# A change to a kernel

A Trainium2 kernel in raw Bass. Each change is traced through the code before it is run; then its result is given, and at the end why.

## The inputs

From the reference program:

~~~python
kernel_name = 'mk_decoder_preln_d2_seqx_r8_f8f5ca'
~~~

The reference program's inputs, by name, type and shape:

~~~text
x: float32 [8, 256, 256]
ctx_2048: float32 [8, 64, 256]
mask_BxS2_ff1: float32 [8, 64]
mask_BxS2_bk0: bool [8, 64]
L0_attn_w_qkv: float32 [256, 6144]
L0_attn_w_o: float32 [2048, 256]
L0_xattn_Wq: float32 [256, 256]
L0_xattn_bq: float32 [256]
L0_xattn_Wk: float32 [256, 256]
L0_xattn_bk: float32 [256]
L0_xattn_Wv: float32 [256, 256]
L0_xattn_bv: float32 [256]
L0_xattn_Wqf: float32 [64, 16]
L0_xattn_Wkf: float32 [64, 16]
L0_xattn_Wo: float32 [256, 256]
L0_xattn_bo: float32 [256]
L0_ffn_weight1: bfloat16 [704, 256]
L0_ffn_weight2: bfloat16 [704, 256]
L0_ffn_weight3: bfloat16 [256, 704]
L1_xattn_norm_w: float32 [256]
L1_xattn_wq: float32 [256, 256]
L1_xattn_wk: float32 [256, 256]
L1_xattn_wv: float32 [256, 256]
L1_xattn_wo: float32 [256, 256]
L1_xattn_wg: float32 [256, 256]
L1_ffn_c_fc: float32 [256, 1024]
L1_ffn_c_proj: float32 [256, 1024]
~~~

## The kernel

This version passes the check below. Parts that the changes do not touch are left out, as marked.

~~~python
from contextlib import ExitStack
import numpy as np
import concourse.bass as bass
from concourse import mybir
F32 = mybir.dt.float32
F16 = mybir.dt.float16
BF16 = mybir.dt.bfloat16
I32 = mybir.dt.int32
ALU = mybir.AluOpType
ACT = mybir.ActivationFunctionType
AX = mybir.AxisListType
RMAX = bass.bass_isa.ReduceOp.max
RADD = bass.bass_isa.ReduceOp.add
P = 128
B, S, D = 8, 256, 256
KT = D // P
ST = S // P
NT = B * ST
H, DH = 16, 128
M = 64
XH, XD = 16, 16
FD = 64
FF = 704
FFT = (FF + P - 1) // P
RB = 88
FR = FF // RB
F2 = 1024
F2T = F2 // P
SPLIT_TOP = 64.0
# ... lines 30 to 33 left out
NP = 4
# ... lines 35 to 54 left out
def attention_part(nc, g, block):
# ... lines 56 to 59 left out
    TP = NT // NP
    NPAIR = 2 * S
    FIRST, BODY = 11, 2 * NP
    ROUNDS = (STEPS - FIRST) // BODY
    EXP_TOP = 2.0 ** -4
    levels, starts = nf4_steps()
    BLK = 64
    SUPER = 32
# ... lines 68 to 74 left out
    BLOCKS = (W3 + KT * FF) // BLK
    CHUNK = -(-BLOCKS // ROUNDS)
# ... lines 77 to 91 left out
    stats = sb("ln_stats", [P, NT, 6])
    mv = sb("ln_mean_var", [P, NT, 2])
    rstd = sb("ln_rstd", [P, NT])
# ... lines 95 to 105 left out
    ctxt = sb("ctx_t", [P, KT, B * M])
    wk0 = sb("wk0_t", [P, KT, D])
    wv0 = sb("wv0_t", [P, KT, D])
    wk1 = sb("wk1_t", [P, KT, D])
# ... lines 110 to 113 left out
    keep0 = sb("keep0", [P, NP])
    k0t = sb("k0_t", [P, KT, B * M])
    vaug = sb("v_aug", [P, NP, 2, XH, XD + 1])
    maski = sb("mask_words", [P, B * M], I32)
    shared = g.shared
    kp = shared[:, :, :].rearrange("p a n -> p (a n)").rearrange("p (b k n) -> p b k n", b=NP, k=KT)
    tf = [shared[:, n, :] for n in range(2)]
# ... lines 121 to 128 left out
    kv_parts = [[t[:, :, 0:XD] for t in kv_heads], [t[:, :, XD:XD + 1] for t in kv_heads]]
    table = sb("nf4_table", [P, COLS], BF16)
    s1t = sb("nf4_s1_by_column", [P, BLOCKS], BF16)
# ... lines 132 to 147 left out
    rep = sb("nf4_rep", [RB, 3, SUPER], BF16)
    divide = sb("nf4_divide", [P, ROUNDS * CHUNK])
    repeat = sb("nf4_repeat", [P, ROUNDS * CHUNK], BF16)
# ... lines 151 to 154 left out
    bank = [g.PS[:, b, :] for b in range(8)]
    half2 = lambda ap: ap.rearrange("p (t n) -> p t n", t=2)
    qk_ps = bank[0:2]
    sc_ps = [half2(b) for b in bank[2:4]]
    sc_both = g.PS[:, 2:4, :].rearrange("p b (t n) -> p (b t) n", t=ST)
    xm_ps = [half2(b) for b in bank[4:6]]
    m_ps = bank[6]
    cs_ps = bank[7]
    w_loaded = [sem("w_loaded0"), sem("w_loaded1")]
    x_loaded = [sem(f"x_loaded{p}") for p in range(NP)]
# ... lines 165 to 185 left out
    mlo_ready = sem("mlo_ready")
# ... lines 187 to 196 left out
    cs_full = sem("colsum_full")
    csraw_ready = sem("csraw_ready")
# ... lines 199 to 202 left out
    first_loads, second_loads, loads = sem("context_and_wk0_loaded"), sem("wv0_loaded"), sem("context_loads")
    k0_full, k0_ready = sem("k0_full"), sem("k0_ready")
    v0_full, vaug_ready = sem("v0_full"), sem("vaug_ready")
    k1_full, k1_ready = sem("k1_full"), sem("k1_ready")
    v1_full, v1_ready = sem("v1_full"), sem("v1_ready")
    kp_full, kp_ready = sem("kp_full"), sem("kp_ready")
    kv_full, kv_ready = sem("kv_full"), sem("kv_ready")
    cleared = sem("cleared")
    mask_ready = sem("mask_ready")
    loads_n = sem("nf4_loads")
    nf = sem("nf4_scale_step")
    block_max_ready = sem("nf4_block_max_ready")
# ... lines 215 to 217 left out
    rep_out, rep_in = sem("nf4_rep_out"), sem("nf4_rep_in")
    divide_ready = sem("nf4_divide_ready")
    lv = sem("nf4_level_step")
    wt_full, wt_ready = sem("wt_full"), sem("wt_ready")
    loads_t = sem("ternary_loads")
# ... lines 223 to 227 left out
    NF_REP = 12
    LOADS = 4
    class Step:
        def __init__(self, i, c):
            self.i, self.c = i, c % BODY
            self.u, self.p, self.par = self.c // NP, self.c % NP, self.c % 2
    def run(eng, step):
        for i in range(FIRST):
            step(i, i, i // NP, i // NP // 2 + 1, None)
        with eng.Fori(0, ROUNDS) as r:
            base = eng.snap(r * BODY)
            hbase = eng.snap(r * 2)
            for k in range(FIRST, FIRST + BODY):
                step(base + k, k, hbase + k // NP, r + (k // NP // 2 + 1), r)
        for i in range(FIRST + ROUNDS * BODY, STEPS + 2):
            step(i, i, i // NP, i // NP // 2 + 1, None)
    def known(i):
        return isinstance(i, int)
    def runs(i, back):
        return not known(i) or 0 <= i - back < STEPS
    def preps(i, c, k, ahead=1):
# ... lines 249 to 254 stand in the diff
    w_q = g.dram["wqkv_d"].rearrange("(k p) (s h e) -> s h p k e", p=P, s=3, e=DH)
    w_vt = g.dram["wqkvt_d"].rearrange("(s h e) d -> s h e d", s=3, e=DH)
    w_o = g.dram["w_o_d"].rearrange("(h e) d -> h e d", e=DH)
    spread = lambda slot, q, s: g.cross[slot, 0:q * s].rearrange("(q s) -> q s", s=s)
    gathered = lambda slot, q, s: g.cross[slot, 0:q * s].partition_broadcast(q)
    @block.sync
    def _(sp):
        def load_head(h, u):
            for s in range(2):
                src = w_q[s, h] if known(h) else w_q[s, bass.ds(h, 1)].squeeze(0)
                sp.dma_start(wst[:, u, s, :].rearrange("p (k e) -> p k e", k=KT), src).then_inc(w_loaded[u], 16)
            src = w_vt[2, h] if known(h) else w_vt[2, bass.ds(h, 1)].squeeze(0)
            sp.dma_start(wst[:, u, 2, :], src).then_inc(w_loaded[u], 16)
            src = w_o[h] if known(h) else w_o[bass.ds(h, 1)].squeeze(0)
# ... lines 269 to 275 left out
        def absmax_to_all(u, number):
            sp.wait_ge(amax_ready, number)
            sp.dma_start(spread(u, P, 4), amax[:, u, :]).then_inc(amax_out, 16)
            sp.wait_ge(amax_out, number * 16)
            sp.dma_start(arows[:, u].rearrange("p q s -> p (q s)"), gathered(u, P, 4)).then_inc(amax_in, 16)
        load_x(0)
        load_head(0, 0)
        for t, a in ((ctxt, "ctx_t"), (wk0, "wk0_d")):
            sp.dma_start(t[:, :, :], view(g.dram[a])).then_inc(first_loads, 16)
        sp.dma_start(bk0[:, :], g.dram["bk0_d"]).then_inc(first_loads, 16)
        sp.dma_start(wv0[:, :, :], view(g.dram["wv0_d"])).then_inc(second_loads, 16)
        sp.dma_start(bv0[:, :], g.dram["bv0_d"].partition_broadcast(P)).then_inc(second_loads, 16)
        load_x(1)
        for t, a in ((wk1, "wk1_d"), (wv1, "wv1_d")):
            sp.dma_start(t[:, :, :], view(g.dram[a])).then_inc(loads, 16)
        sp.dma_start(bdk[:, :], g.dram["bdk_d"]).then_inc(loads, 16)
        sp.dma_start(keep0[:, :], g.dram["keep0_d"]).then_inc(loads, 16)
        load_x(2)
        load_x(3)
        for n, a in enumerate(("w1_d", "w2_d")):
            sp.dma_start(table[:, n * FULL * D:(n + 1) * FULL * D].rearrange("p (j d) -> p j d", d=D),
                         g.dram[a][0:FULL * P, :].rearrange("(j p) d -> p j d", p=P)).then_inc(loads_n, 16)
            sp.dma_start(table[n * HALF:(n + 1) * HALF, WTAIL:WTAIL + D], g.dram[a][FULL * P:FF, :]).then_inc(loads_n, 16)
        sp.dma_start(table[:, W3:W3 + KT * FF].rearrange("p (k n) -> p k n", k=KT),
                     view(g.dram["w3_d"])).then_inc(loads_n, 16)
        load_head(1, 1)
        sp.dma_start(maski[:, :], g.dram["mask1_d"].partition_broadcast(P)).then_inc(mask_loaded, 16)
# ... lines 303 to 308 stand in the diff
                at = n * FULL * QB
                places.append((t[:, at:at + FULL * QB].rearrange("p (j q) -> p j q", q=QB),
                               flat[n, 0:FULL * P * QB].rearrange("(j p q) -> p j q", p=P, q=QB)))
                places.append((t[n * HALF:(n + 1) * HALF, 2 * FULL * QB:2 * FULL * QB + QB],
                               flat[n, FULL * P * QB:NBLK].rearrange("(p q) -> p q", q=QB)))
            at = (2 * FULL + 1) * QB
            places.append((t[:, at:at + KT * R3].rearrange("p (k j) -> p k j", k=KT),
                           flat[2, :].rearrange("(k p j) -> p k j", p=P, j=R3)))
            return places
        by_super = lambda flat: flat.rearrange("n (r c) -> r n c", r=RB)
        sp.wait_ge(block_max_ready, 3)
        for mine, flat in by_column(s1t, g.scratch[0]):
# ... lines 321 to 347 stand in the diff
        sp.dma_start(lin_rows[:, :, :].rearrange("p q s -> p (q s)"), gathered(5, P, 5)).then_inc(lin_max_in, 16)
        absmax_to_all(1, 4)
        load_prepared(4, 0)
        for dst, src in g.small_loads:
            sp.dma_start(dst, src).then_inc(late_loads, 16)
        with sp.Fori(2, H // 2 - 1) as r:
            for u in range(2):
                absmax_to_all(u, r * 2 + (u + 1))
                load_prepared(r * 2 + (u + 1), 1 - u)
        absmax_to_all(0, H - 1)
        load_prepared(H - 1, 1)
        absmax_to_all(1, H)
        sp.wait_ge(late_loads, 16 * len(g.small_loads))
    @block.gpsimd
    def _(pool):
# ... lines 363 to 365 left out
        for n, m in enumerate((g.ident, g.identb, g.identh)):
# ... lines 367 to 372 left out
        nc.gpsimd.memset(vaug[:, :, :, :, :], 0.0).then_inc(cleared, 1)
        nc.gpsimd.memset(smax[:, :], 0.0).then_inc(cleared, 1)
        pool.wait_ge(consts_ready, 1)
        def rstd_of(p):
            tiles = slice(TP * p, TP * (p + 1))
# ... lines 378 to 380 left out
        nc.gpsimd.memset(g.v1[:, :, :, :, :], 0.0).then_inc(cleared, 1)
        nc.gpsimd.memset(g.kv0[:, :, :, :], 0.0).then_inc(cleared, 1)
        for p in range(1, NP):
# ... lines 384 to 406 left out
    def _(act):
        def split_hi(u, h, a):
            for s in (2 * a, 2 * a + 1):
                last = nc.scalar.activation(wst[:, u, s, :], wst[:, u, s, :], ACT.Copy, scale=wsc[:, u, s:s + 1])
            last.then_inc(wscaled, 1)
            act.wait_ge(wscaled, h * 2 + (1 + a))
            nc.scalar.activation(whi[:, u, 2 * a:2 * a + 2], wst[:, u, 2 * a:2 * a + 2], ACT.Copy).then_inc(whi_ready, 1)
        def value_out_hi(u):
            nc.scalar.activation(mhi[:, u].rearrange("p k d -> p (k d)"), m_ps, ACT.Copy,
                                 scale=1.0 / SPLIT_TOP).then_inc(mhi_ready, 1)
        def token_half(t):
            act.wait_ge(xnt_full, t + 1)
            nc.scalar.activation(xnh[:, :, t * P:(t + 1) * P],
                                 qk_ps[t % 2][:, 0:KT * P].rearrange("p (k n) -> p k n", k=KT),
                                 ACT.Copy).then_inc(xnh_ready, 1)
# ... lines 422 to 425 left out
        act.wait_ge(amax_out, 16)
        act.dma_start(arows[:, 0].rearrange("p q s -> p (q s)"), gathered(0, P, 4)).then_inc(amax_in, 16)
        act.wait_ge(first_loads, 48)
        for m in range(KT):
            act.wait_ge(k0_full, m + 1)
# ... lines 431 to 439 stand in the diff
                rows, cols = slice(a * FD, (a + 1) * FD), slice(a * (XD + 1), (a + 1) * (XD + 1))
                for b in range(2):
                    for e in range(2):
                        last = nc.scalar.activation(
                            g.kv0[rows, 2 * q + b, 4 * e:4 * e + 4, cols],
                            bank[4 + e][rows, 0:4 * 2 * 34].rearrange("p (j b c) -> p j b c", j=4, b=2)[:, :, b, cols],
                            ACT.Copy)
            last.then_inc(kv_ready, 1)
        for t in range(NT):
            if t + TP < NT:
# ... lines 450 to 464 stand in the diff
                split_hi(0, 0, t // 2)
        key_values(NP - 1)
        act.wait_ge(m_full, 1)
# ... lines 468 to 473 stand in the diff
                    nc.scalar.activation(qk[:, st.par, s, :], qk_ps[s], ACT.Copy).then_inc(qk_ready, 1)
            if later_head(i, c, 1):
                act.wait_ge(m_full, h + 1)
                value_out_hi(st.u)
            if preps(i, c, 2):
# ... lines 479 to 482 left out
            if runs(i, 1):
# ... lines 484 to 487 left out
                nc.scalar.activation(nbias[:, :], nmax[:, :], ACT.Copy, bias=float(np.log(EXP_TOP)),
                                     scale=unscale[:, s1_.u, 0:1]).then_inc(nbias_ready, 1)
                act.wait_ge(nbias_ready, i)
                for t in range(TP):
                    last = nc.scalar.activation(prob[:, s1_.par, t, :], sc_ps[t // ST][:, t % ST, :], ACT.Exp,
                                                bias=nbias[:, t:t + 1], scale=unscale[:, s1_.u, 0:1],
                                                accum_out=rowsum[:, s1_.par, t:t + 1])
                last.then_inc(exp_ready, 1)
            if known(i) and i == KV_HI:
                act.wait_ge(lin_step, 9)
                for n, (kv, hi, _) in enumerate(kv_parts):
                    nc.scalar.activation(hi, kv, ACT.Copy, scale=g.lin_scale[:, 1 + n:2 + n]).then_inc(kv_halves, 1)
            for n in range(2):
                if known(i) and i == ROUNDING[n]:
                    act.wait_ge(tern, 2)
                    nc.scalar.activation(tf[n], tf[n], ACT.Copy, bias=ROUND, scale=trec[:, n:n + 1]).then_inc(tround, 1)
                if known(i) and i == ROUNDING[n] + 2:
                    act.wait_ge(tclamp, n + 1)
                    nc.scalar.activation((g.t1, g.t2)[n][:, :, :].rearrange("p a b -> p (a b)"), tf[n], ACT.Copy,
                                         bias=-ROUND).then_inc(tdone, 1)
        run(act, step)
        for w in range(4):
            act.wait_ge(wt_full, w + 1)
            nc.scalar.activation(g.w12t[:, w // KT, w % KT, :], bank[w % 2].bitcast(BF16)[:, 0:FF],
                                 ACT.Copy).then_inc(wt_ready, 1)
        for q in range(2):
            act.wait_ge(wt_full, 5 + q)
            for k in range(3 * q, 3 * q + 3):
                rows = min(P, FF - k * P)
                last = nc.scalar.activation(g.w3t[0:rows, k, :],
                                            bank[2 + q].bitcast(BF16)[0:rows, k % 3 * D:(k % 3 + 1) * D], ACT.Copy)
            last.then_inc(wt_ready, 1)
    @block.vector
    def _(dve):
# ... lines 522 to 535 left out
        def scales(u, h):
# ... lines 537 to 542 left out
            nc.vector.reciprocal(wsc[:, u, :], amall[:, u, :]).then_inc(recip_ready, 1)
# ... lines 544 to 548 left out
            nc.vector.tensor_scalar(unscale[:, u, 0:1], unscale[:, u, 0:1],
                                    float(DH) ** -0.5 / SPLIT_TOP ** 2, None, ALU.mult).then_inc(unscale_ready, 1)
            nc.vector.tensor_scalar(unscale[:, u, 1:2], unscale[:, u, 1:2], 1.0 / SPLIT_TOP, None,
                                    ALU.mult).then_inc(unscale_ready, 1)
        def value_out_lo(u):
            nc.vector.scalar_tensor_tensor(out=mlo[:, u].rearrange("p k d -> p (k d)"), in0=m_ps,
                                           scalar=1.0 / SPLIT_TOP, in1=mhi[:, u].rearrange("p k d -> p (k d)"),
                                           op0=ALU.mult, op1=ALU.subtract).then_inc(mlo_ready, 1)
        def context_values():
            dve.wait_ge(second_loads, 32)
            dve.wait_ge(cleared, 1)
            dve.wait_ge(v0_full, NP)
            for a in range(2):
                rows = slice(a * M, (a + 1) * M)
                nc.vector.memset(vaug[rows, :, a, :, XD:XD + 1], 1.0).then_inc(vaug_ready, 1)
                for p in range(NP):
                    nc.vector.tensor_tensor(vaug[rows, p, a, :, 0:XD],
                                            bank[4 + p // 2][rows, p % 2 * D:(p % 2 + 1) * D].rearrange("p (h e) -> p h e", e=XD),
                                            bv0[rows, :].rearrange("p (h e) -> p h e", e=XD), ALU.add).then_inc(vaug_ready, 1)
# ... lines 568 to 580 left out
        def chain(instruction):
            count[0] += 1
            instruction.then_inc(nf, 1)
        def after_chain():
            dve.wait_ge(nf, count[0])
        def block_max(n):
            a, z = n * BLOCKS // 3, (n + 1) * BLOCKS // 3
            nc.vector.tensor_reduce(s1t[:, a:z], table[:, a * BLK:z * BLK].rearrange("p (b w) -> p b w", w=BLK), AX.X,
                                    ALU.max, apply_absolute_value=True).then_inc(block_max_ready, 1)
# ... lines 590 to 607 left out
        for t in range(NT):
            if t in (1, 5):
                statistics(2 + t // 4)
            if t + TP < NT:
                xn_lo(t + TP)
            if t + TP + 2 < NT:
                normalise(t + TP + 2)
            if t % 2 == 0:
                if t == 0:
                    dve.wait_ge(loads, 16 * LOADS)
                n = t // 2
# ... lines 619 to 631 stand in the diff
            wide = lambda t: t[:, :].unsqueeze(2).broadcast_to([RB, 3, SUPER])
            dve.wait_ge(nsum_in, 32)
            nc.vector.tensor_reduce(sboth[:, :], mrows[:, :, :].rearrange("p q s -> p s q"), AX.X,
                                    ALU.max).then_inc(smax_ready, 1)
            chain(nc.vector.tensor_reduce(sall[:, :], srows[:, :, :].rearrange("p q s -> p s q"), AX.X, ALU.add))
            after_chain()
# ... lines 638 to 643 left out
            chain(nc.vector.reciprocal(rec3[:, :], cabs[:, :]))
# ... lines 645 to 647 left out
            chain(nc.vector.reciprocal(rqf[:, :], qf[:, :]))
# ... lines 649 to 657 left out
            chain(nc.vector.tensor_tensor(rep[:, :, :], qs[:, :, :], wide(mean), ALU.add))
            assert count[0] == NF_REP, count
        def level_part(r, k):
            cols = table[:, bass.ds(r * (CHUNK * BLK), CHUNK * BLK)]
            by_block = lambda ap: ap.rearrange("p (b w) -> p b w", w=BLK)
            scale = lambda t: t[:, bass.ds(r * CHUNK, CHUNK)].unsqueeze(2).broadcast_to([P, CHUNK, BLK])
# ... lines 664 to 666 left out
            if k == 0:
                nc.vector.tensor_tensor(by_block(cols), by_block(cols), scale(divide), ALU.mult).then_inc(lv, 1)
# ... lines 669 to 681 left out
            else:
# ... lines 683 to 689 left out
                nc.vector.tensor_tensor(by_block(cols), by_block(pos[:, :]), scale(repeat), ALU.mult).then_inc(lv, 1)
        def linear_scales():
# ... lines 692 to 698 left out
            nc.vector.scalar_tensor_tensor(out=top(0, 1), in0=top(0, 1), scalar=float(D), in1=top(2, 3), op0=ALU.mult,
                                           op1=ALU.add).then_inc(lin_step, 1)
            dve.wait_ge(lin_step, 3)
            nc.vector.scalar_tensor_tensor(out=top(2, 3), in0=top(0, 1), scalar=float(XD), in1=top(1, 2), op0=ALU.mult,
                                           op1=ALU.mult).then_inc(lin_step, 1)
            dve.wait_ge(lin_step, 4)
            nc.vector.reciprocal(lin_rec[:, :], top(2, 5)).then_inc(lin_step, 1)
# ... lines 706 to 713 left out
        def step(i, c, h, nth, r):
            st, s1_, s2 = Step(i, c), Step(i, c - 1), Step(i, c - 2)
            un = (st.u + 1) % 2
            if runs(i, 2):
                dve.wait_ge(exp_ready, i - 1)
                nc.vector.reciprocal(rrow[:, s2.par, :], rowsum[:, s2.par, :]).then_inc(rrh_ready, 1)
                with nc.allow_low_precision("the half that the other half corrects"):
                    nc.vector.reciprocal(rhl[:, s2.par, :, 0], rowsum[:, s2.par, :]).then_inc(rrh_ready, 1)
# ... lines 722 to 732 left out
            if known(i) and i == 0:
# ... lines 734 to 737 left out
            if runs(i, 2):
                dve.wait_ge(cs_full, i - 1)
                halves = cs_ps[:, 0:2 * TP].rearrange("p (t a) -> p t a", a=2)
# ... lines 741 to 745 left out
                if not known(i) or i >= 3:
                    dve.wait_ge(x_added, i - 2)
                dve.wait_ge(csum_ready, i - 1)
            if runs(i, 2):
                for t in range(TP):
                    if t % ST == 0:
                        dve.wait_ge(xm_full, (i - 2) * 2 + t // ST + 1)
                    last = nc.vector.scalar_tensor_tensor(
                        out=g.X[:, TP * s2.p + t, :], in0=xm_ps[t // ST][:, t % ST, :], scalar=csum[:, t:t + 1],
                        in1=g.X[:, TP * s2.p + t, :], op0=ALU.mult, op1=ALU.add)
# ... lines 756 to 764 stand in the diff
                dve.wait_ge(divide_ready, 1)
            for n in range(2):
                if i == SUM_ABS[n]:
                    dve.wait_ge(loads_t, 32)
                    nc.vector.tensor_reduce(tsum[:, n:n + 1], tf[n], AX.X, ALU.add,
                                            apply_absolute_value=True).then_inc(tsum_ready, 1)
                if i == ROUNDING[n] + 1:
                    dve.wait_ge(tround, n + 1)
                    nc.vector.tensor_scalar(tf[n], tf[n], ROUND - 1.0, ROUND + 1.0, ALU.max, ALU.min).then_inc(tclamp, 1)
            if i == LIN_MAX:
                dve.wait_ge(early_loaded, 16 * len(g.early_loads))
                for n, w in enumerate((g.wq0[:, :, :].rearrange("p k n -> p (k n)"), g.bdq[:, :], g.bq0[:, :])):
                    nc.vector.tensor_reduce(lin_max[:, n:n + 1], w, AX.X, ALU.max,
                                            apply_absolute_value=True).then_inc(lin_max_ready, 1)
            if i == KV_MAX:
                dve.wait_ge(kv_ready, NP)
                for n, (kv, _, _) in enumerate(kv_parts):
# ... lines 782 to 785 left out
            if i == KV_HI + 1:
                dve.wait_ge(kv_halves, 2)
                for n, (kv, hi, lo) in enumerate(kv_parts):
                    nc.vector.scalar_tensor_tensor(out=lo, in0=kv, scalar=g.lin_scale[:, 1 + n:2 + n], in1=hi,
                                                   op0=ALU.mult, op1=ALU.subtract)
            if i == TERNARY:
# ... lines 792 to 798 left out
                nc.vector.reciprocal(trec[:, :], g.tscale[:, :]).then_inc(tern, 1)
                nc.vector.tensor_scalar(g.tscale255[:, :], g.tscale[:, 1:2], 1.0 / 255.0, None, ALU.mult)
                dve.wait_ge(mask_loaded, 16)
                nc.vector.tensor_copy(g.maskf[:, :, :], maski[:, :].rearrange("p (b m) -> p b m", m=M)).then_inc(mask_ready, 1)
# ... lines 803 to 812 left out
                nc.vector.reciprocal(sprod[:, :], g.unhidden[:, :]).then_inc(hidden, 1)
# ... lines 814 to 818 left out
    def _(pe):
        def keys(out, w, done):
            for m in range(KT):
                for k in range(KT):
                    last = nc.tensor.matmul(out[m], w[:, k, m * P:(m + 1) * P], ctxt[:, k, :], start=k == 0, stop=k == KT - 1)
                last.then_inc(done, 1)
# ... lines 825 to 828 left out
            for k in range(KT):
                last = nc.tensor.transpose(qk_ps[t % 2][:, k * P:(k + 1) * P], xn[:, t % 2, k * P:(k + 1) * P],
                                           g.ident[:, :])
            last.then_inc(xnt_full, 1)
        def key_features(n):
            if n >= 2:
# ... lines 835 to 848 stand in the diff
        def key_values(p):
            pe.wait_ge(kp_ready, 2 * p + 2)
            if p >= 1:
                pe.wait_ge(kv_ready, p)
            for j in range(XH // 2):
                last = nc.tensor.matmul(bank[4 + j // 4][:, j % 4 * 68:(j % 4 + 1) * 68],
# ... lines 855 to 862 left out
        keys(bank[2:4], wk0, k0_full)
        transpose_tokens(2)
        transpose_tokens(3)
        pe.wait_ge(second_loads, 32)
        for p in range(NP):
            for k in range(KT):
                last = nc.tensor.matmul(bank[4 + p // 2][:, p % 2 * D:(p % 2 + 1) * D], ctxt[:, k, p * P:(p + 1) * P],
# ... lines 870 to 879 stand in the diff
            if t % 4 == 0 and t > 0:
                if t == 4:
                    pe.wait_ge(vaug_ready, 2 * (NP + 1))
# ... lines 883 to 890 stand in the diff
                last = pair_matmuls(nc, m_ps[:, k * D:(k + 1) * D],
                                    (whi[:, u, 2, k * P:(k + 1) * P], wlo[:, u, 2, k * P:(k + 1) * P]),
# ... lines 893 to 904 stand in the diff
                cols = slice(NPAIR * st.p, NPAIR * (st.p + 1))
                for s in range(2):
                    if not known(i) or i >= 1:
                        pe.wait_ge(qk_ready, i * 2 - 1 + s)
                    for k in range(KT):
                        ws = slice(k * DH, (k + 1) * DH)
# ... lines 911 to 913 left out
            if runs(i, 1):
                pe.wait_ge(qk_ready, i * 2)
                if not known(i) or i >= 2:
                    pe.wait_ge(exp_ready, i - 1)
                for b in range(2):
                    for t in range(ST):
                        q = slice(b * S + t * P, b * S + (t + 1) * P)
                        kk = slice(b * S, (b + 1) * S)
# ... lines 922 to 924 left out
            if runs(i, 2):
                if s2.p == 0:
                    pe.wait_ge(mlo_ready, h + 1)
                if not known(i) or i >= 3:
                    pe.wait_ge(x_added, i - 2)
                for b in range(2):
                    for t in range(ST):
                        rows = slice((TP * s2.p + b * ST + t) * P, (TP * s2.p + b * ST + t + 1) * P)
# ... lines 933 to 938 left out
                if not known(i) or i >= 3:
                    pe.wait_ge(csum_ready, i - 2)
                for b in range(2):
                    for t in range(ST):
                        at = (b * ST + t) * 2
                        for q in range(ST):
                            n = b * ST + q
                            nc.tensor.matmul(cs_ps[:, at:at + 2], probh[:, s2.par, n, t * P:(t + 1) * P],
                                             rhl[:, s2.par, n, :], start=q == 0, stop=False)
                            last = nc.tensor.matmul(cs_ps[:, at:at + 1], probl[:, s2.par, n, t * P:(t + 1) * P],
                                                    rhl[:, s2.par, n, 0:1], start=False, stop=q == ST - 1)
                last.then_inc(cs_full, 1)
# ... lines 951 to 956 stand in the diff
        for n in range(2):
            for k in range(KT):
                w = n * KT + k
                if w >= 2:
                    pe.wait_ge(wt_ready, w - 1)
                for m in range(FULL):
                    at = n * FULL * D + m * D + k * P
                    nc.tensor.transpose(bank[w % 2].bitcast(BF16)[:, m * P:(m + 1) * P], table[:, at:at + P],
                                        g.identb[:, :])
                half = slice(n * HALF, (n + 1) * HALF)
                nc.tensor.transpose(bank[w % 2].bitcast(BF16)[:, FULL * P:FF], table[half, WTAIL + k * P:WTAIL + (k + 1) * P],
                                    g.identb[half, half]).then_inc(wt_full, 1)
        for q in range(2):
            for k in range(3 * q, 3 * q + 3):
                rows = min(P, FF - k * P)
                for n in range(KT):
                    at = k % 3 * D + n * P
                    src = table[:, W3 + n * FF + k * P:W3 + n * FF + k * P + rows]
                    last = nc.tensor.transpose(bank[2 + q].bitcast(BF16)[0:rows, at:at + P], src, g.identb[:, :])
            last.then_inc(wt_full, 1)
    ctx.close()
def streams_part(nc, g, block):
# ... lines 979 to 997 left out
    PA = [g.PS[:, 2 * (b % STREAMS), :] for b in R]
    PB = [g.PS[:, 2 * (b % STREAMS) + 1, :] for b in R]
    both = [g.PS[:, 2 * (b % STREAMS):2 * (b % STREAMS) + 2, :] for b in R]
    tiles = lambda ap: ap.rearrange("p (t n) -> p t n", t=2)
    row_tiles = [slice(P // 2 * r, P // 2 * (r + 1)) for r in range(2)]
# ... lines 1003 to 1039 left out
    mem_s_full, mem_max, mem_sub, mem_exp, mem_sum, mem_rden, mem_pn = (
        two(k) for k in ("s_full", "max", "sub", "exp", "sum", "rden", "pn"))
# ... lines 1042 to 1045 left out
    ter_h_full, ter_relu, ter_sq, ter_max, ter_scale = (twot(k) for k in ("h_full", "relu", "sq", "max", "scale"))
# ... lines 1047 to 1059 left out
    for place in range(2 * FFT + 3):
        for back, part in enumerate(("ab PE .87", "tanh ACT .29", "u DVE .33", "h DVE .39", "hi ACT .32", "lo POOL .64")):
# ... lines 1062 to 1073 left out
    for t in range(ST):
        work += [f"mem{t}_{w}" for w in ("s PE 1.19" + (" mem_qt mem_kbd mem_ge" if t == 0 else ""),
                                         "max DVE 1.13", "sub DVE 1.14", "exp ACT .96", "sum DVE 1.13", "rd DVE .17",
# ... lines 1077 to 1091 left out
    by_head = lambda s: prob[s].rearrange("p (h m) -> p h m", m=M)
# ... lines 1093 to 1101 left out
    def _(pool):
        def stage(s, name, layer, part):
# ... lines 1104 to 1114 left out
            elif part == "pn":
                t = tile_of(layer)
                pool.wait_ge(mem_rden[t], n[s])
                nc.gpsimd.tensor_tensor(by_head(s), by_head(s), den[s][:, t, :].unsqueeze(2).broadcast_to([P, XH, M]),
# ... lines 1119 to 1125 left out
    def _(act):
        def stage(s, name, layer, part):
            if part == "xt":
                ln = norms[layer]
                act.wait_ge(ln["xt_full"], n[s])
                if layer in ("lin", "fat"):
                    nc.scalar.activation(xt[s][:, :, :], tiles(PA[s]), ACT.Copy).then_inc(ln["xt_ready"], 1)
                elif layer == "mem":
                    for k in range(KT):
                        last = nc.scalar.activation(xt[s][:, k, :], tiles(PA[s])[:, k, :], ACT.Copy,
                                                    scale=g.normw[:, k:k + 1])
                    last.then_inc(mem["xt_ready"], 1)
                else:
                    nc.scalar.activation(xh[s], tiles(PA[s]), ACT.Copy).then_inc(ffn_hi if layer == "ffn" else ter_hi, 1)
            elif name == "lin_qt":
                act.wait_ge(lin_q_full, n[s])
                for m in range(KT):
                    last = nc.scalar.activation(qt[s][:, m, :], tiles(PB[s])[:, m, :], ACT.Identity,
                                                bias=g.bq_scaled[:, m:m + 1], scale=g.lin_scale[:, 0:1])
# ... lines 1145 to 1149 left out
            elif name == "lin_ote":
                act.wait_ge(lin_ot_full, n[s])
                nc.scalar.activation(ot[s][:, :, :], tiles(PA[s]), ACT.Copy).then_inc(lin_ot, 1)
            elif layer == "ffn" and part.startswith("tanh"):
# ... lines 1154 to 1156 left out
                nc.scalar.activation(ht[s][0:rows, m, :], (PB, PA)[m % 2][s][0:rows, 0:S], ACT.Tanh,
                                     scale=0.5).then_inc(ffn_tanh[s], 1)
            elif layer == "ffn" and part.startswith("hi"):
# ... lines 1160 to 1162 left out
                nc.scalar.activation(hh[s][0:rows, m, :], ht[s][0:rows, m, :], ACT.Copy).then_inc(ffn_hh[s], 1)
# ... lines 1164 to 1169 left out
            elif name == "fat_pte":
                act.wait_ge(fat_pt_full, n[s])
                nc.scalar.activation(attt[s], tiles(PA[s]), ACT.Copy).then_inc(fat_pt, 1)
            elif name == "mem_qt":
                act.wait_ge(mem_q_full, n[s])
                nc.scalar.activation(qt[s][:, :, :], tiles(PB[s]), ACT.Copy).then_inc(mem_q, 1)
            elif name == "mem_ge":
                act.wait_ge(mem_g_full, n[s])
                nc.scalar.activation(gate[s][:, :, :], tiles(PA[s]), ACT.Tanh, scale=0.5).then_inc(mem_g, 1)
# ... lines 1179 to 1182 left out
            elif part == "pte":
                t = tile_of(layer)
                act.wait_ge(mem_pt_full[t], n[s])
                nc.scalar.activation(pt[s], both[s].rearrange("p b n -> p (b n)"),
                                     ACT.Copy).then_inc(mem_pt[t], 1)
            elif layer in ("mem0", "mem1") and part == "ote":
                t = tile_of(layer)
                act.wait_ge(mem_o_full[t], n[s])
                nc.scalar.activation(ot[s][:, :, t * P:(t + 1) * P], PA[s][:, 0:KT * P].rearrange("p (k n) -> p k n", k=KT),
                                     ACT.Copy, scale=g.anykey[:, s:s + 1]).then_inc(mem_o[t], 1)
            elif part == "relu":
                t = tile_of(layer)
                act.wait_ge(ter_max[t], n[s])
                nc.scalar.activation(hid[s], both[s].rearrange("p b n -> p (b n)"), ACT.Relu,
                                     scale=g.tscale[:, 0:1]).then_inc(ter_relu[t], 1)
            elif part == "sq":
# ... lines 1199 to 1201 left out
                nc.scalar.activation(hid[s], hid[s], ACT.Square, scale=small[s][:, 7:8]).then_inc(ter_sq[t], 1)
            elif part == "nte":
                t = tile_of(layer)
                act.wait_ge(ter_nt_full[t], n[s])
                nc.scalar.activation(numt[s], PA[s].bitcast(F16), ACT.Copy).then_inc(ter_nt[t], 1)
        in_turns("ACT", stage)
    @block.vector
    def _(dve):
# ... lines 1210 to 1215 left out
        before = {"ffn": lin["added"], "fat": ffn["added"], "mem": fat["added"], "ter": mem["added"]}
# ... lines 1217 to 1247 left out
        def add_bank(s, full, bank, layer):
            dve.wait_ge(full, n[s])
            nc.vector.tensor_tensor(xs[s][:, :, :], xs[s][:, :, :], tiles(bank[s]), ALU.add).then_inc(
                norms[layer]["added"], 1)
        def stage(s, name, layer, part):
# ... lines 1253 to 1266 left out
            elif name == "lin_rden":
                dve.wait_ge(lin_den, n[s])
                nc.vector.reciprocal(den[s][:, :, :], den[s][:, :, :]).then_inc(lin_rden, 1)
# ... lines 1270 to 1301 left out
            elif name == "fat_rsum":
                dve.wait_ge(fat_exp, n[s])
                nc.vector.reciprocal(small[s][:, 2:4], small[s][:, 2:4]).then_inc(fat_rsum, 1)
# ... lines 1305 to 1330 left out
        def memory_stage(s, t, part):
# ... lines 1332 to 1341 left out
            elif part == "rd":
                dve.wait_ge(mem_sum[t], n[s])
                nc.vector.reciprocal(den[s][:, t, :], den[s][:, t, :]).then_inc(mem_rden[t], 1)
        def ternary_stage(s, t, part):
# ... lines 1346 to 1353 left out
            elif part == "c0":
                dve.wait_ge(ter_step[s], s // STREAMS * 3 * ST + 3 * t + 1)
                nc.vector.reciprocal(small[s][:, 6:7], small[s][:, 5:6]).then_inc(ter_step[s], 1)
# ... lines 1357 to 1374 left out
    def _(pe):
# ... lines 1376 to 1393 left out
        def stage(s, name, layer, part):
# ... lines 1395 to 1428 left out
            elif layer == "ffn" and part.startswith("ab"):
# ... lines 1430 to 1435 left out
                bank = (PB, PA)[m % 2][s]
# ... lines 1437 to 1544 left out
    names, engine, length, after = [], [], [], []
# ... lines 1546 to 1551 left out
        after.append([j for d in before or names[-2:-1] for j in made[d]])
# ... lines 1553 to 1588 left out
def decoder(nc, a, out):
    g = Shared()
    ctx = ExitStack()
    g.dram = a
# ... lines 1593 to 1605 left out
    g.scratch = nc.dram_tensor("block_scales", [2, 3, FF * D // 64], BF16, kind="Internal").ap()
# ... lines 1607 to 1613 left out
    flat = g.shared[:, :, :].rearrange("p a n -> p (a n)").bitcast(F16)
# ... lines 1615 to 1618 left out
    g.k1t = sb("k1_t", [P, KT, B * M])
    g.v1 = sb("v1", [P, B, XH // 2, 2, XD])
# ... lines 1621 to 1650 left out
    g.PS = ctx.enter_context(nc.psum_tensor("banks", [P, 8, 512], F32))
# ... lines 1652 to 1698 left out
~~~

## The check

Each version is built for the chip and then run in the instruction-level simulator with its race detector on. The run must end, and the outputs must be finite and agree with the reference within bounds. A version can fail by a data race, a semaphore race, a deadlock, NaN or inf, wrong values, a read of memory that it has not written, or a refusal by the build. The simulator fills memory that was never written with NaN and refuses most reads of bytes that still belong to an earlier tile.

## Change 1, to the kernel above

~~~diff
--- before.py
+++ after.py
@@ -249,6 +249,7 @@
         return c % NP == k and (not known(i) or 0 <= i // NP + ahead < H) and runs(i, 0)
     def later_head(i, c, k):
         return c % NP == k and (not known(i) or i // NP >= 1) and runs(i, 0)
+    MEMORY_KEYS, MEMORY_VALUES = (1, 2), (3, 5, 6, 7)
     SUM_ABS, TERNARY, ROUNDING = (3, 4), 6, (7, 8)
     LIN_MAX, KV_MAX, LIN_SCALE, KV_HI = 1, 5, 9, FIRST + ROUNDS * BODY
     view = lambda a: a.rearrange("(k p) n -> p k n", p=P)
@@ -303,6 +304,10 @@
         for dst, src in g.early_loads:
             sp.dma_start(dst, src).then_inc(early_loaded, 16)
         load_prepared(2, 0)
+        absmax_to_all(1, 2)
+        sp.wait_ge(kv_ready, NP)
+        for n, (name, kt) in enumerate((("c_fc_d", KT), ("c_proj_d", F2T))):
+            sp.dma_start(tf[n].rearrange("p (k n) -> p k n", k=kt), view(g.dram[name])).then_inc(loads_t, 16)
         def by_column(t, flat):
             places = []
             for n in range(2):
@@ -321,27 +326,23 @@
             sp.dma_start(flat, mine).then_inc(s1_out, 16)
         sp.wait_ge(s1_out, 16 * 5)
         sp.dma_start(s1[:, :, :], by_super(g.scratch[0])).then_inc(s1_in, 16)
-        sp.wait_ge(kv_ready, NP)
-        sp.dma_start(tf[0].rearrange("p (k n) -> p k n", k=KT), view(g.dram["c_fc_d"])).then_inc(loads_t, 16)
-        absmax_to_all(1, 2)
         sp.wait_ge(nsum_ready, 2)
         sp.dma_start(spread(2, RB, 3), srow[:, :]).then_inc(nsum_out, 16)
         sp.dma_start(spread(3, P, 2), smax[:, :]).then_inc(nsum_out, 16)
         sp.wait_ge(nsum_out, 32)
         sp.dma_start(srows[:, :, :].rearrange("p q s -> p (q s)"), gathered(2, RB, 3)).then_inc(nsum_in, 16)
         sp.dma_start(mrows[:, :, :].rearrange("p q s -> p (q s)"), gathered(3, P, 2)).then_inc(nsum_in, 16)
-        sp.dma_start(tf[1].rearrange("p (k n) -> p k n", k=F2T), view(g.dram["c_proj_d"])).then_inc(loads_t, 16)
-        sp.wait_ge(nf, NF_REP)
-        sp.dma_start(by_super(g.scratch[1]), rep[:, :, :]).then_inc(rep_out, 16)
-        sp.wait_ge(rep_out, 16)
-        for mine, flat in by_column(repeat, g.scratch[1]):
-            sp.dma_start(mine, flat).then_inc(rep_in, 16)
         absmax_to_all(0, 3)
         load_prepared(3, 1)
         sp.wait_ge(tsum_ready, 2)
         sp.dma_start(spread(4, P, 2), tsum[:, :]).then_inc(tsum_out, 16)
         sp.wait_ge(tsum_out, 16)
         sp.dma_start(trows[:, :, :].rearrange("p q s -> p (q s)"), gathered(4, P, 2)).then_inc(tsum_in, 16)
+        sp.wait_ge(nf, NF_REP)
+        sp.dma_start(by_super(g.scratch[1]), rep[:, :, :]).then_inc(rep_out, 16)
+        sp.wait_ge(rep_out, 16)
+        for mine, flat in by_column(repeat, g.scratch[1]):
+            sp.dma_start(mine, flat).then_inc(rep_in, 16)
         sp.wait_ge(lin_max_ready, 5)
         sp.dma_start(spread(5, P, 5), lin_max[:, :]).then_inc(lin_max_out, 16)
         sp.wait_ge(lin_max_out, 16)
@@ -431,9 +432,17 @@
             nc.scalar.activation(k0t[:, m, :], bank[2 + m], ACT.Identity, bias=bk0[:, m:m + 1]).then_inc(k0_ready, 1)
         token_half(2)
         token_half(3)
-        for m in range(KT):
+        def memory_keys(m):
             act.wait_ge(k1_full, m + 1)
-            nc.scalar.activation(g.k1t[:, m, :], bank[6 + m], ACT.Copy, scale=float(XD) ** -0.5).then_inc(k1_ready, 1)
+            nc.scalar.activation(g.k1t[:, m, :], m_ps, ACT.Copy, scale=float(XD) ** -0.5).then_inc(k1_ready, 1)
+        def memory_values(q):
+            act.wait_ge(v1_full, q + 1)
+            for a in range(2):
+                rows = slice(a * M, (a + 1) * M)
+                last = nc.scalar.activation(
+                    g.v1[rows, 2 * q:2 * q + 2, :, a, 0:XD].rearrange("p b j e -> p (b j) e"),
+                    cs_ps[rows, D:2 * D].rearrange("p (j e) -> p j e", e=XD), ACT.Copy)
+            last.then_inc(v1_ready, 1)
         def key_values(q):
             act.wait_ge(kv_full, q + 1)
             for a in range(2):
@@ -450,15 +459,6 @@
                 token_half(t + TP)
             if t % 4 == 0 and t > 0:
                 key_values(t // 4 - 1)
-            if t % 4 == 1:
-                q = t // 4
-                act.wait_ge(v1_full, q + 1)
-                for a in range(2):
-                    rows = slice(a * M, (a + 1) * M)
-                    last = nc.scalar.activation(
-                        g.v1[rows, 2 * q:2 * q + 2, :, a, 0:XD].rearrange("p b j e -> p (b j) e"),
-                        bank[6 + q % 2][rows, 0:D].rearrange("p (j e) -> p j e", e=XD), ACT.Copy)
-                last.then_inc(v1_ready, 1)
             if t in (0, 2):
                 act.wait_ge(w_loaded[0], 64)
                 act.wait_ge(wscale_ready, 1)
@@ -468,6 +468,10 @@
         value_out_hi(0)
         def step(i, c, h, nth, r):
             st = Step(i, c)
+            if known(i) and i in MEMORY_KEYS:
+                memory_keys(MEMORY_KEYS.index(i))
+            if known(i) and i in MEMORY_VALUES:
+                memory_values(MEMORY_VALUES.index(i))
             if runs(i, 0):
                 for s in range(2):
                     act.wait_ge(qk_full, i * 2 + s + 1)
@@ -619,13 +623,6 @@
                 dve.wait_ge(kp_full, n + 1)
                 nc.vector.tensor_scalar(kp[:, n // KT, n % KT, :], bank[2 + n % 2], 0.0, keep0[:, n // KT:n // KT + 1],
                                         ALU.max, ALU.mult).then_inc(kp_ready, 1)
-            if t in (4, 6, 8):
-                dve.wait_ge(loads_n, 80)
-                block_max(t // 2 - 2)
-            if t == NT - 1:
-                dve.wait_ge(cleared, 2)
-                dve.wait_ge(block_max_ready, 3)
-                nc.vector.reciprocal(divide[:, 0:BLOCKS], s1t[:, :]).then_inc(divide_ready, 1)
         dve.wait_ge(mhi_ready, 1)
         value_out_lo(0)
         def scale_codes():
@@ -756,9 +753,15 @@
                 last.then_inc(x_added, 1)
             if not known(i):
                 return
-            if i == 0:
+            if i < 3:
+                dve.wait_ge(loads_n, 80)
+                block_max(i)
+            if i == 3:
+                dve.wait_ge(cleared, 2)
+                dve.wait_ge(block_max_ready, 3)
+                nc.vector.reciprocal(divide[:, 0:BLOCKS], s1t[:, :]).then_inc(divide_ready, 1)
                 block_sums()
-            if i == 2:
+            if i == 5:
                 scale_codes()
             if i == FIRST - 1:
                 dve.wait_ge(rep_in, 16 * 5)
@@ -835,14 +838,23 @@
                 pe.wait_ge(kp_ready, n - 1)
             nc.tensor.matmul(bank[2 + n % 2], k0t[:, n % KT, n // KT * P:(n // KT + 1) * P], bdk[:, :],
                              start=True, stop=True).then_inc(kp_full, 1)
+        def memory_keys(m):
+            if m == 0:
+                pe.wait_ge(mlo_ready, 1)
+                pe.wait_ge(loads, 16 * LOADS)
+            else:
+                pe.wait_ge(k1_ready, m)
+            for k in range(KT):
+                last = nc.tensor.matmul(m_ps, wk1[:, k, m * P:(m + 1) * P], ctxt[:, k, :], start=k == 0, stop=k == KT - 1)
+            last.then_inc(k1_full, 1)
         def memory_values(q):
-            if q >= 2:
-                pe.wait_ge(v1_ready, q - 1)
+            if q >= 1:
+                pe.wait_ge(v1_ready, q)
             own = wv1[:, :, :].rearrange("p k (j a e) -> p k a j e", a=2, e=XD)
             for b in range(2 * q, 2 * q + 2):
                 for a in range(2):
                     for k in range(KT):
-                        last = nc.tensor.matmul(bank[6 + q % 2][a * M:(a + 1) * M, b % 2 * P:(b % 2 + 1) * P]
+                        last = nc.tensor.matmul(cs_ps[a * M:(a + 1) * M, D + b % 2 * P:D + (b % 2 + 1) * P]
                                                 .rearrange("p (j e) -> p j e", e=XD),
                                                 ctxt[:, k, b * M:(b + 1) * M], own[:, k, a], start=k == 0, stop=k == KT - 1)
             last.then_inc(v1_full, 1)
@@ -870,10 +882,8 @@
                                         wv0[:, k, :], start=k == 0, stop=k == KT - 1)
             last.then_inc(v0_full, 1)
         pe.wait_ge(loads, 16 * LOADS)
-        keys(bank[6:8], wk1, k1_full)
         pe.wait_ge(cleared, 4)
         pe.wait_ge(k0_ready, KT)
-        pe.wait_ge(k1_ready, KT)
         for t in range(NT):
             if t + TP < NT:
                 transpose_tokens(t + TP)
@@ -883,8 +893,6 @@
                 key_values(t // 4 - 1)
             if t % 2 == 0:
                 key_features(t // 2)
-            if t % 4 == 1:
-                memory_values(t // 4)
         key_values(NP - 1)
         def value_out(u):
             for k in range(KT):
@@ -893,12 +901,15 @@
                                     (whi[:, u, 3, :], wlo[:, u, 3, :]), True, True)
             last.then_inc(m_full, 1)
         pe.wait_ge(wlo_ready, 2)
-        pe.wait_ge(v1_ready, NP)
         value_out(0)
         pe.wait_ge(xnl_ready, NT)
         pe.wait_ge(kv_ready, NP)
         def step(i, c, h, nth, r):
             st, s1_, s2 = Step(i, c), Step(i, c - 1), Step(i, c - 2)
+            if known(i) and i in MEMORY_KEYS:
+                memory_keys(MEMORY_KEYS.index(i))
+            if known(i) and i in MEMORY_VALUES:
+                memory_values(MEMORY_VALUES.index(i))
             if runs(i, 0):
                 if st.p == 0:
                     pe.wait_ge(wlo_ready, h * 2 + 1)
@@ -951,6 +962,8 @@
             if later_head(i, c, 0):
                 pe.wait_ge(wlo_ready, h * 2 + 2)
                 pe.wait_ge(mlo_ready, h)
+                if known(i) and i == NP:
+                    pe.wait_ge(k1_ready, KT)
                 value_out(st.u)
         run(pe, step)
         pe.wait_ge(lv, ROUNDS * 8 * STEP_OPS)
~~~

### Trace

1. The hunks, in order.
- Constants: `MEMORY_KEYS = (1, 2)`, `MEMORY_VALUES = (3, 5, 6, 7)`.
- SP: `absmax_to_all(1, 2)`, the `kv_ready` wait and both `tf` loads move ahead of the `block_max_ready` wait.
- SP: the `nf`/`rep_out`/`rep_in` block moves behind the `tsum` exchange.
- ACT: the `k1t` and `v1` copies become `memory_keys` (reads `m_ps`, bank 6) and `memory_values` (reads `cs_ps[rows, D:2*D]`, bank 7), called at the top of `step`.
- DVE: `block_max` moves to steps 0 to 2, the `divide` reciprocal and `block_sums` to step 3, `scale_codes` to step 5.
- PE: `memory_keys` writes `m_ps`; `memory_values` writes bank 7, columns 256 to 511; both run at the top of `step`. The prologue waits on `k1_ready` and `v1_ready` go; a `k1_ready >= KT` wait is added at `i == NP`.

2. Bank 6. Is `m_ps` free at PE step 1? `value_out(0)` wrote it; ACT reads it in `value_out_hi(0)`, DVE in `value_out_lo(0)` after `mhi_ready >= 1`. `memory_keys(0)` waits `mlo_ready >= 1`, which follows both reads. At step 2, `memory_keys(1)` waits `k1_ready >= 1`, ACT's read of m=0. At step 4 `value_out` waits `k1_ready >= 2`. The output is 128 × `B*M` = 512 fp32, one bank. With `v1_ready` gone from the prologue, `value_out(0)` is now the first printed user of bank 6. Bank 6 is ordered.

3. Bank 7, the existing users. PE step i (from 2) has matmuls into `cs_ps[:, at:at+2]`, `at` = 0, 2, 4, 6, from step 3 on behind `csum_ready >= i-2`, and increments `cs_full` to i-1. DVE step i waits `cs_full >= i-1` and reads `cs_ps[:, 0:8]`; its reading lines (741 to 745) are left out, but the PE wait on `csum_ready` shows that this counter releases the bank. All 128 partitions are involved.

4. Bank 7, the new PE writes. PE step 2 finishes with `cs_full = 1`. The next PE instructions are `memory_values(0)` at the top of step 3. For q=0 the wait `if q >= 1` is skipped, so the matmuls into columns 256 to 511 of bank 7 have no wait at all. The same increment `cs_full = 1` releases DVE step 2 to read columns 0 to 7 of bank 7. Does anything hold the PE until `csum_ready >= 1`? That wait stands later in step 3, just before the column-sum matmuls. So eight PE matmuls (b 2 × a 2 × k 2) into bank 7 and a DVE read of bank 7 start from one event, on the same quadrants, unordered. The Trainium skill, PSUM — Partial Sum Buffer, states that two engines on one bank and quadrant collide even at disjoint columns, and that the guard has to be by bank. This is an unordered pair on every schedule.

5. The later trips repeat it. q=1 at step 5 waits only `v1_ready >= 1` (met in ACT step 3), while DVE step 4 reads after `cs_full = 3`. q=2 at step 6 and q=3 at step 7 likewise overlap DVE steps 5 and 6. ACT's read in its step 3 follows `v1_full >= 1`; PE's later column sums in step 3 need an order against it. ACT's `memory_values(0)` precedes its `qk_ready` increments for step 3 (values 7, 8), but PE step 3 waits only `qk_ready >= 6` and `exp_ready >= 2`; the latter comes from ACT step 2 (ACT step i gives `exp_ready = i`). So PE's column-sum writes of step 3 are not ordered against ACT's bank 7 read either, nor is DVE's step 2 read. Three unguarded pairings exist.

6. Written-bits in bank 7. Each `memory_values` group (b, a) opens with `start=True` and completes both k before the next group; matmuls complete in program order, as the Trainium skill, TensorE: Matmul & The Clock Gate, states. A start clears bits, not data, so finished sums in columns 0 to 7 and 256 to 511 stay. The column-sum groups are contiguous and also open with a start. Values are sound.

7. Who writes `g.v1` and `g.k1t` before they are read? Pool clears `g.v1`; PE waits `cleared >= 4` in its prologue, and ACT's copy follows `v1_full`, after that. The readers are in `streams_part`, whose lines are left out.

8. SP against DVE, for cycles. New SP order: absmax 2, `kv_ready`, `tf` loads, `block_max_ready >= 3` (DVE step 2), `s1` round trip, `nsum_ready >= 2` (DVE step 3, `block_sums`), `nsum_in`, `absmax_to_all(0, 3)`, `load_prepared(3, 1)`, `tsum_ready >= 2` (DVE step 4), `nf >= 12` (DVE step 5), `lin_max_ready >= 5` (steps 1 and 5).
- DVE step 3 needs `s1_in` after step 2's `block_max`: SP supplies it without waiting on anything later. `loads_t = 32` is already issued for steps 3 and 4.
- DVE step 5, `scale_codes`, waits `nsum_in >= 32`, issued before absmax 3. No cycle.
- DVE step 6 needs the `tsum` exchange, which sits behind `absmax_to_all(0, 3)` and `load_prepared(3, 1)`. In the passing code the same two calls precede it and step 6 is unchanged, so their conditions are met by step 6 without it; moving the `nf` block out only shortens that path.
- `rep_in` is needed at step 10 and issued after step 5.
- absmax 2 moved earlier, past `block_max_ready` and `kv_ready`. Its producer `amax_ready = 2` is in lines left out; `load_head(1, 1)` is issued earlier on SP, and the waits it skipped do not feed it in any printed line.
No deadlock appears in the printed lines.

9. PE and ACT at the step tops. ACT step 1 waits `k1_full >= 1`; PE step 1 needs `mlo_ready >= 1` from DVE's prologue. PE step 2 needs `k1_ready >= 1`, ACT's first act in step 1. PE step 6 needs `v1_ready >= 2` from ACT step 5, which needs PE step 5's start. Each chain points backwards.

10. `tf` aliases `kp` through `shared`; both loads still follow `kv_ready >= NP`, which follows the last PE read of `kp`. The `divide` reciprocal keeps `cleared >= 2` and `block_max_ready >= 3`. `scale_codes` at step 5 precedes the `divide_ready` use at step 10.

11. Weighing. The hunks on bank 6, the SP order and the DVE moves close. Bank 7 does not: at PE step 3 the writes of `memory_values(0)` have no wait, while DVE reads the same bank and quadrants after `cs_full = 1`, and ACT's read meets PE's column sums without order. The bytes are disjoint, so the outcome depends on the detector tracking banks; the check names PSUM bank conflicts among races. The forecast is a data race on bank 7, first at step 3.

Verdict before the run: it fails with a data race (chance of passing: 22 in 100).

### Result

The version failed with a data race.

~~~text
PsumBankConflict: PSUM bank conflict (core 0): DVE READ(banks) and the earlier PE WRITE(banks) both use PSUM bank 7, partitions 0-31, and nothing orders them: the earlier instruction is PE instruction #184 and engine DVE is only synchronized with PE instructions through #178.
Prior Instruction I-2330 :  PE Matmult out=[dt.float32@banks_set+3968:[[4096, 64], [1, 128]]] in=[dt.float32@wv1_t_set+256:[[512, 128], [32, 8], [1, 16]], dt.float32@ctx_t_set+576:[[1024, 128], [1, 64]]] start_tensor_calc=False stop_tensor_calc=True tile_size=(128, 64) tile_position=(0, 0) 
Current Instruction I-1290 : DVE TensorScalarPtr wait:S[colsum_full]>=1 out=[dt.float32@colsum_raw_set:[[4, 128], [1, 4]]] in=[dt.float32@banks_set+3585:[[4096, 128], [2, 4]], dt.float32@unscale_set+1:[[4, 128], [1, 1]]] op0=AluOpType.mult reverse0=False op1=AluOpType.bypass reverse1=False apply_transpose=False is_tensor_scalar_addr=False is_scalar_tensor_tensor=False is_tensor_tensor_scan=False negate_second_output=False  update:S[csraw_ready]++1
~~~

## Trying a fix

Steps 4 and 5 of the trace found this. DVE's `colsum_full >= 1` read at column 1 collides with PE #184, the (b=1, a=0, k=1) matmul of `memory_values(0)`. A repair can hold PE for `csum_ready`, and its column sums for `v1_ready`, at steps 3, 5, 6 and 7.

~~~diff
--- before.py
+++ after.py
@@ -849,4 +849,5 @@
             last.then_inc(k1_full, 1)
         def memory_values(q):
+            pe.wait_ge(csum_ready, MEMORY_VALUES[q] - 2)
             if q >= 1:
                 pe.wait_ge(v1_ready, q)
@@ -950,4 +951,6 @@
                 if not known(i) or i >= 3:
                     pe.wait_ge(csum_ready, i - 2)
+                if known(i) and i in MEMORY_VALUES:
+                    pe.wait_ge(v1_ready, MEMORY_VALUES.index(i) + 1)
                 for b in range(2):
                     for t in range(ST):
~~~

Bank 7 now passes in one chain: DVE's read of step i-1, PE's value matmuls, ACT's copy, PE's column sums, DVE's read of step i. The counts are `csum_ready` 1, 3, 4, 5 and `v1_ready` 1 to 4. DVE step i-1 needs no printed signal from PE or ACT step i, so no cycle is seen. The remaining risk is a left-out DVE wait, or a second fault in the moved SP and DVE work. Chance of passing: 85 in 100.

The patched version passed the check.

The run confirms that the check reports nothing more; it did not run the patched version on a chip. The patch cures the fault: each new wait guards a bank 7 pair of its own. It gives up overlaps, among them the value matmuls with DVE's read of the previous step, and ACT's copy with the same step's column sums. No run tested either hunk alone. That no left-out DVE wait closes a cycle was a guess, which the run bears out.

## Why change 1 failed

The rule that decides is in the message and in the Trainium skill, PSUM — Partial Sum Buffer: two engines on one bank × quadrant collide whatever the addresses. Before the change these matmuls ran ahead of the steps, and `v1_ready >= NP` closed them before the first column sums. That page reports error 1004 and wrong reads on a chip when such accesses overlap (not run).

The trace in hindsight. Step 4 decided it. Step 5 says `exp_ready >= 2` "comes from ACT step 2 (ACT step i gives `exp_ready = i`)", which recounts correctly, as `runs(i, 1)` starts at i=1. Its "waits only `qk_ready >= 6` and `exp_ready >= 2`" is too narrow: before the column sums PE step 3 also waits `x_added >= 1` and `csum_ready >= 1`. Both come from DVE step 2, which waits for nothing of ACT step 3 in the printed lines, so no printed wait orders ACT's read, as the step concludes; PE lines left out of the same step could hold another wait. Step 11 says that the check names PSUM bank conflicts among races, which is false: the printed check names a data race and a semaphore race and says nothing of banks. Its doubt about bank tracking is settled by the message. Step 3 inferred DVE's read from left-out lines; I-1290 confirms it, on the odd columns. Steps 7 and 8 rested on left-out lines and on the passing code; the patched version keeps that SP order and passes in the simulator. Step 5's ACT pairings are not in the message; the patched version orders them: the `v1_ready` wait holds PE's column sums behind ACT's read, and the `csum_ready` wait, through PE's matmuls and `v1_full`, puts ACT's read after DVE's read of the previous step.

To carry over. When matmul outputs move into spare columns of a PSUM bank that another engine already reads, list every access to that bank × quadrant and check that waits, directly or through a chain, order every two accesses made by different engines. Check the first trip in particular, where a guard such as `if q >= 1` drops the wait.
